# A change to a kernel

A Trainium2 kernel in raw Bass. Each change is traced through the code before it is run; then its result is given, and at the end why.

## The kernel

This version passes the check below. Parts that the changes do not touch are left out, as marked.

~~~python
from contextlib import ExitStack
import concourse.bass as bass
from concourse import mybir
P = 128
ALU = mybir.AluOpType
ACT = mybir.ActivationFunctionType
AX = mybir.AxisListType
F32 = mybir.dt.float32
BF16 = mybir.dt.bfloat16
I32 = mybir.dt.int32
U32 = mybir.dt.uint32
class Steps:
    def __init__(self, eng, sem, base=0):
        self.eng, self.sem, self.base, self.n = eng, sem, base, 0
    def __call__(self, ins):
        self.n += 1
        ins.then_inc(self.sem, 1)
        self.eng.wait_ge(self.sem, self.base + self.n)
# ... lines 19 to 24 left out
    def __init__(self, eng, sem, lanes, base=0):
        self.eng, self.sem, self.base, self.n = eng, sem, base, 0
        self.last = [0] * lanes
# ... lines 28 to 31 left out
        self.last[lane] = self.n
# ... lines 33 to 35 left out
def staggered(eng, count, depth, stages, turn=2):
# ... lines 37 to 42 left out
def wait(eng, sem, value):
    if not (isinstance(value, int) and value <= 0):
        eng.wait_ge(sem, value)
def over(ap, n):
    return ap.unsqueeze(2).to_broadcast([ap.shape[0], ap.shape[1], n])
def row_sums(nc, lanes, parts):
    tt = nc.vector.tensor_tensor
# ... lines 50 to 65 left out
    for l, _ in each:
        lanes.join(l)
def square_sums(nc, lanes, parts):
    tt = nc.vector.tensor_tensor
# ... lines 70 to 81 left out
    for l, _, _, _ in each:
        lanes.join(l)
def exact_root(nc, step, a, y, w):
    tt, ts, stt = nc.vector.tensor_tensor, nc.vector.tensor_scalar, nc.vector.scalar_tensor_tensor
# ... lines 86 to 103 left out
def first_weights(nc, w, C, E, ctx):
    K = C // P
    sb = lambda name, shape: ctx.enter_context(nc.sbuf_tensor(name, shape, F32))
# ... lines 107 to 111 left out
    w_in = nc.alloc_semaphore(name="b_w_in")
    def load(eng):
        eng.dma_start(wr[:], w["Wr"].rearrange("(k p) e -> p k e", p=P)).then_inc(w_in, 16)
        eng.dma_start(br[:], w["br"].unsqueeze(0)).then_inc(w_in, 16)
        for dst, name in ((wq, "Wq"), (wk, "Wk"), (wv, "Wv")):
            eng.dma_start(dst[:], w[name].rearrange("(k p) n -> p k n", p=P)).then_inc(w_in, 16)
        for dst, name in ((bq, "bq"), (bk, "bk")):
            eng.dma_start(dst[:], w[name].rearrange("(k p) -> p k", p=P),
                          allow_slow_non_contiguous=True).then_inc(w_in, 16)
        eng.dma_start(bv[:], w["bv"].unsqueeze(0).to_broadcast([P, C])).then_inc(w_in, 16)
    return (wq, wk, wv, bq, bk, bv, wr, br, w_in), load
def norm_and_project(nc, x_dram, xn_dram, mask_dram, kbias_dram, w, shared, load_ahead, qs_dram, ks_dram, vs_dram, ffn_dram, B, T, C, HEADS,
                     HV, ctx):
    sb = lambda name, shape, dt=F32: ctx.enter_context(nc.sbuf_tensor(name, shape, dt))
    ps = lambda name, shape, dt=F32: ctx.enter_context(nc.psum_tensor(name, shape, dt))
    sem = lambda name: nc.alloc_semaphore(name=name)
    K = C // P
    TT = 4
    CH = TT * P
    NT = B * T // P
    HT = NT // B
    N = B * T // CH
    NB = N // B
    D = C // HEADS
    E = w["Wr"].shape[1]
    SLOTS = 2
    NQ = vs_dram.shape[0] // B
    HQ = HEADS // NQ
# ... lines 140 to 145 left out
    q0 = sb("ln_q0", [P, 4, C])
# ... lines 147 to 150 left out
    SUM, NM, VAR, ROOT, REC, NSH, NSL, ZS, MASK = range(9)
# ... lines 152 to 176 left out
    chain, quotient_chain, sum_chain = sem("ln_chain"), sem("ln_quotient"), sem("ln_sum_chain")
# ... lines 178 to 198 left out
    with nc.Block() as block:
        @block.sync
        def _(sp):
# ... lines 202 to 218 left out
            def store(c):
                b, u = divmod(c, NB)
                for i in range(4):
                    sp.wait_ge(parts_ok, c * 4 + (i + 1))
                    dst = (qs_dram, ks_dram)[i // 2]
                    m = i % 2
                    hi, mid, lo = (parts[:, i, p:p + 1, :] for p in range(3))
                    dst = dst[:, :, u * CH:(u + 1) * CH][b * C + m * P:b * C + m * P + P]
                    if i < 2:
                        rows = ((0, 3, parts[:, i]), (3, 2, parts[:, i, 0:2]), (5, 1, hi))
                    else:
                        rows = ((0, 3, hi.to_broadcast([P, 3, CH])), (3, 2, mid.to_broadcast([P, 2, CH])), (5, 1, lo))
# ... lines 231 to 248 left out
            HB = kbias_dram.shape[0] // B
            for b in range(B):
                dst = kbias_dram[b * HB:(b + 1) * HB].rearrange("h (t p) -> t h p", p=P)
                sp.dma_start(dst, kb[b * HT:(b + 1) * HT].unsqueeze(1).to_broadcast([HT, HB, P])).then_inc(stored, 16)
            sp.wait_ge(stored, 16 * (N + 1 + B))
            sp.wait_ge(va_out, 16 * NQ * N)
# ... lines 255 to 259 left out
        def _(pool):
# ... lines 261 to 266 left out
            nc.gpsimd.memset(va[:, :, :, D:D + 1], 1.0).then_inc(va_set, 1)
            def low(t0):
                for t in (t0, t0 + 1):
                    pool.wait_ge(nhi_ok, t + 1)
                    nc.gpsimd.tensor_tensor(lo[:, t % 4, :], q0[:, t % 4, :], hi[:, t % 4, :], ALU.subtract).then_inc(nlo_ok, 1)
            def last_part(c):
                for i in range(4):
                    pool.wait_ge(mid_ok, c * 4 + (i + 1))
                    nc.gpsimd.tensor_tensor(parts[:, i, 2, :], r[:, i, :], parts[:, i, 1, :], ALU.subtract).then_inc(parts_ok, 1)
# ... lines 276 to 284 left out
        def _(pe):
            pe.wait_ge(ident_ok, 1)
            def turn(n):
# ... lines 288 to 357 left out
        def _(act):
# ... lines 359 to 365 left out
            def quotient(t0):
                for t in (t0, t0 + 1):
                    act.wait_ge(root_ok, t // HT + 1)
                    wait(act, xn_ok, t - 3)
                    nc.scalar.activation(q0[:, t % 4, :], c_[:, t, :], ACT.Copy, scale=st[:, REC, t:t + 1]).then_inc(quot_ok, 1)
# ... lines 371 to 374 left out
            def take(c):
# ... lines 376 to 384 left out
            def hidden(c):
                b = c // NB
# ... lines 387 to 394 left out
            def take_values(c):
                if c == 0:
                    act.wait_ge(va_set, 1)
                wait(act, va_out, c * (16 * NQ))
                for i in range(2):
                    act.wait_ge(vb_ok, c * 2 + (i + 1))
                    nc.scalar.activation(va[:, 2 * i:2 * i + 2, :, 0:D], vb[:, i].rearrange("p t (h d) -> p t h d", d=D),
# ... lines 402 to 411 left out
            for c in range(N):
                take(c)
# ... lines 414 to 424 left out
        def _(dve):
            step = Steps(dve, chain)
# ... lines 427 to 437 left out
            def variances(b):
                of = [slice(i * HT // 2, (i + 1) * HT // 2) for i in range(2)]
                square_sums(nc, sums, [(acc[:, q], sq[:, o], st[:, SUM, q]) for q, o in zip(quarters[b], of)])
                ts(st[:, VAR, half[b]], st[:, SUM, half[b]], 1.0 / C, 1e-5, ALU.mult, ALU.add).then_inc(var_ok, 1)
            def roots(b):
# ... lines 443 to 446 left out
                step(nc.vector.reciprocal(st[:, REC, s], st[:, ROOT, s]))
                step(ts(st[:, 9, s], st[:, ROOT, s], 4097.0, None, ALU.mult))
                step(tt(st[:, 10, s], st[:, 9, s], st[:, ROOT, s], ALU.subtract))
                step(tt(st[:, NSH, s], st[:, 10, s], st[:, 9, s], ALU.subtract))
                stt(st[:, NSL, s], st[:, NSH, s], -1.0, st[:, ROOT, s], ALU.mult, ALU.subtract).then_inc(root_ok, 1)
                dve.wait_ge(root_ok, b + 1)
            def quotient(t0):
                pair = [(i, t0 + i, (t0 + i) % 4) for i in range(2)]
                for i, t, b in pair:
                    dve.wait_ge(quot_ok, t + 1)
                    ts(hi[:, b, :].bitcast(I32), q0[:, b, :].bitcast(I32), -4096, None,
# ... lines 458 to 469 left out
                for i, t, b in pair:
                    lanes.join(i)
                    stt(x[:, t, :], pr[:, i, :], st[:, REC, t:t + 1], q0[:, b, :], ALU.mult, ALU.add).then_inc(xn_ok, 1)
# ... lines 473 to 480 left out
            def split(c):
                for i in range(4):
                    dve.wait_ge(hi_ok, c * 4 + (i + 1))
                    wait(dve, parts_ok, (c - 1) * 4 + i + 1 if c else 0)
                    tt(r[:, i, :], qf[:, i, :], parts[:, i, 0, :], ALU.subtract).then_inc(r_ok, 1)
            def biased(c):
                wait(dve, va_ok, c * 2)
                for i in range(2):
                    dve.wait_ge(pv_ok, c * 4 + (i + 1))
                    tt(vb[:, i], pv[:, i], bv[:].unsqueeze(1).to_broadcast([P, 2, C]), ALU.add).then_inc(vb_ok, 1)
            def output(c):
                b = c // NB
                if c % NB == 0:
# ... lines 494 to 498 left out
                for i in range(2):
                    dve.wait_ge(pv_ok, c * 4 + (2 + i + 1))
                    stt(fo[:, c % 2, 2 * i:2 * i + 2, :], pv[:, i], 0.5,
                        b2h[:, b:b + 1, :].to_broadcast([P, 2, C]), ALU.mult, ALU.add).then_inc(fo_ok, 1)
# ... lines 503 to 514 left out
            for c in range(N):
                if c == NB:
# ... lines 517 to 523 left out
                elif c == 1:
                    variances(1)
                elif c == 2:
                    roots(1)
                elif c == N - 2:
                    zero_sums(0)
                elif c == N - 1:
# ... lines 531 to 535 left out
            dve.wait_ge(turned, 1)
            ts(kb[:], pg[0:NT, 0:P], -1.0, 2.0 ** 32, ALU.add, ALU.mult).then_inc(kb_ok, 1)
def attention(nc, qs_dram, ks_dram, vs_dram, kbias_dram, mask_dram, att_dram, slots_dram, B, T, C, HEADS, HV, ctx):
    sb = lambda name, shape, dt=F32: ctx.enter_context(nc.sbuf_tensor(name, shape, dt))
    ps = lambda name, shape, dt=F32: ctx.enter_context(nc.psum_tensor(name, shape, dt))
    sem = lambda name: nc.alloc_semaphore(name=name)
    D = C // HEADS
    HQ = 4
    NQ = B * HEADS // HQ
    QB = 512
    NB = T // QB
    KT = T // P
    R0, R1 = 6 * D + 1, 6 * D + 4
    NEG = -2.0 ** 32
    BF16_ONES = 0x3F803F80
# ... lines 551 to 558 stand in the diff
    for qb in range(NB):
        d = 4 * qb
        for kt in range(d):
            groups.append((qb, [(kt, 0, 512, 0)]))
        groups.append((qb, [(d, 0, 512, 0)]))
        groups.append((qb, [(d + 1, 128, 384, 0), (d + 3, 384, 128, 384)]))
        groups.append((qb, [(d + 2, 256, 256, 0)]))
    NG, N1 = len(groups), len(first)
    ends = [i for i, f in enumerate(first) if f[2] + f[3] == (f[1] + 1) * P]
# ... lines 568 to 602 stand in the diff
    prob = sb("c_prob", [P, NP, HQ, QB])
    osb = sb("c_osb", [P, QB])
    idf = sb("c_idf", [P, P])
    idb = sb("c_idb", [P, P], BF16)
    negk = sb("c_negk", [P, P], BF16)
    cut = sb("c_cut", [P, W1])
    spare = sb("c_spare", [P, 2, W1])
# ... lines 610 to 617 stand in the diff
    pf = ps("c_pf", [P, NF, W1])
    pst = ps("c_pst", [P, NS, QB])
    po = ps("c_po", [P, QB])
    pm = ps("c_pm", [P, QB])
    qk_in = [sem(f"c_qk_in{h}") for h in range(HQ)]
    v_in = [sem(f"c_v_in{i}") for i in range(2)]
    mask_in = sem("c_mask_in")
    const_p = sem("c_const_p")
    const_v = sem("c_const_v")
    score_ok = sem("c_score_ok")
    exp_ok = sem("c_exp_ok")
    values_ok = sem("c_values_ok")
    first_ok = sem("c_first_ok")
    max_ok = sem("c_max_ok")
    split_ok = sem("c_split_ok")
    mturn_ok = sem("c_mturn_ok")
    mtake_ok = sem("c_mtake_ok")
    rows_in = sem("c_rows_in")
    take_ok = sem("c_take_ok")
    turn_ok = sem("c_turn_ok")
    att_ok = sem("c_att_ok")
    chain = sem("c_chain")
    chain2 = sem("c_chain2")
    att_out = sem("c_att_out")
    spare_ok = sem("c_spare_ok")
    NZ, XW = 24, slots_dram.shape[1]
    NSLOT = slots_dram.shape[0] // P
    TOP_K = 4
# ... lines 646 to 656 stand in the diff
            def load(m, s):
                for hh in range(HQ):
                    h = m * HQ + hh
                    sp.dma_start(qa[0:6 * D, s, hh, :], qs_dram[bass.ds(h * (6 * D), 6 * D)]).then_inc(qk_in[hh], 16)
                    sp.dma_start(ka[0:6 * D, s, hh, :], ks_dram[bass.ds(h * (6 * D), 6 * D)]).then_inc(qk_in[hh], 16)
# ... lines 662 to 686 stand in the diff
            nc.gpsimd.memset(idb[:], 0.0)
            nc.gpsimd.memset(cut[:], 0.0)
            nc.gpsimd.memset(negk[:], 0.0).then_inc(const_p, 1)
            pool.wait_ge(const_p, 1)
            for t in (idf, idb):
                nc.gpsimd.affine_select(out=t[:], in_=t[:], compare_op=ALU.not_equal, fill=1.0, base=0,
                                        pattern=[[-1, P]], channel_multiplier=1)
            nc.gpsimd.affine_select(out=cut[:, W1 - P:], in_=cut[:, W1 - P:], compare_op=ALU.is_ge, fill=NEG, base=0,
                                    pattern=[[-1, P]], channel_multiplier=1)
            nc.gpsimd.affine_select(out=negk[:], in_=negk[:], compare_op=ALU.is_ge, fill=NEG, base=0,
                                    pattern=[[1, P]], channel_multiplier=-1).then_inc(const_p, 1)
            pool.wait_ge(const_p, 2)
            nc.gpsimd.memset(ka[6 * D:].rearrange("p a b t -> p (a b t)").bitcast(U32), BF16_ONES).then_inc(const_v, 1)
            pool.wait_ge(const_v, 2)
            nc.gpsimd.memset(zero[:], 0.0).then_inc(zero_ok, 1)
            pool.wait_ge(zero_ok, 1)
            for g in range(NSLOT // NZ):
                if g:
                    pool.wait_ge(filled, 16 * g)
                nc.gpsimd.iota(zero[:].bitcast(I32)[:, :, C:C + 1], pattern=[[P, NZ], [1, 1]], base=B * T * TOP_K + g * NZ * P,
                               channel_multiplier=1).then_inc(zero_ok, 1)
                pool.wait_ge(zero_ok, g + 2)
                pool.dma_start(slots_dram.rearrange("(n p) c -> p n c", p=P)[:, g * NZ:(g + 1) * NZ, :], zero[:]).then_inc(filled, 16)
            for n in range(NQ):
                pool.wait_ge(att_ok, n * NB + NB)
                pool.dma_start(att_dram[:, n:n + 1], att[:, n:n + 1]).then_inc(att_out, 16)
            pool.wait_ge(att_out, 16 * NQ)
            pool.wait_ge(filled, 16 * (NSLOT // NZ))
        @block.tensor
# ... lines 716 to 790 stand in the diff
            nc.vector.memset(mx[:], 0.0).then_inc(const_v, 1)
# ... lines 792 to 844 stand in the diff
    ps = lambda name, shape, dt=F32: ctx.enter_context(nc.psum_tensor(name, shape, dt))
    sem = lambda name: nc.alloc_semaphore(name=name)
    K, TT = C // P, 4
    CH = TT * P
    NCH = T // CH
    NQ = 4
    G = sb("d_gamma", [P, C])
    Bt = sb("d_beta", [P, C])
    ident = sb("d_ident", [P, P])
    chunk_view = lambda t: t[:].rearrange("p a b -> p (a b)").rearrange("p (s t c) -> p s t c", s=2, t=TT)
    x, ff, x1, y1 = (chunk_view(t) for t in spare)
    xn = sb("d_xn", [P, 2, TT, C])
    at = sb("d_at", [P, 2, NQ, TT, C // NQ])
    o = sb("d_o", [P, 2, TT, C])
# ... lines 859 to 861 left out
    NR, E = prob.shape[1], prob.shape[2]
    NP = C // 32
    L = T // M
# ... lines 865 to 879 left out
    chain = [sem(f"d_chain{i}") for i in range(4)]
# ... lines 881 to 885 left out
    turn_ok = sem("d_turn_ok")
    x1_out = [sem(f"d_x1_out{i}") for i in range(2)]
    y1_out = [sem(f"d_y1_out{i}") for i in range(2)]
    N, DEPTH = B * NCH, 6
    place = lambda a, u, s: a.rearrange("(n p) c -> p n c", p=P)[:, bass.ds((u + s * NCH) * TT, TT), :]
    with nc.Block() as block:
        @block.sync
        def _(sp):
            sp.dma_start(G[:], gamma.unsqueeze(0).to_broadcast([P, C])).then_inc(w_in, 16)
            sp.dma_start(Bt[:], beta.unsqueeze(0).to_broadcast([P, C])).then_inc(w_in, 16)
            sp.dma_start(w[:], wqkv.rearrange("(k p) n -> p k n", p=P)).then_inc(wp_in, 16)
            sp.dma_start(rw[:], router_w.rearrange("(k p) e -> p k e", p=P)).then_inc(wp_in, 16)
            def load_attention(n, u, s):
                wait(sp, o_ok, n - 1)
                sp.dma_start(xn[:, s], place(xn_dram, u, s)).then_inc(in_ok[s], 16)
                for q in range(NQ):
                    sp.dma_start(at[:, s, q], att_dram[:, s * NQ + q, bass.ds(u * TT, TT), :]).then_inc(in_ok[s], 16)
# ... lines 903 to 913 left out
        def _(pool):
# ... lines 915 to 919 left out
            def add_beta(n, u, s):
                pool.wait_ge(gm_ok, n + 1)
                nc.gpsimd.tensor_tensor(o[:, s], o[:, s], Bt[:].unsqueeze(1).to_broadcast([P, TT, C]),
# ... lines 923 to 925 left out
        def _(act):
            def root(i):
                def body(n, u, s):
                    act.wait_ge(var_ok[i], n + 1)
                    nc.scalar.activation(rt[:, i, s], va[:, i, s], ACT.Sqrt).then_inc(root_ok[i], 1)
                return body
            def take(n, u, s):
                act.wait_ge(turn_ok, n + 1)
# ... lines 934 to 936 left out
            def take_queries(n, u, s):
                for i in range(2):
                    act.wait_ge(pq_ok, n * 4 + (i + 1))
                    nc.scalar.activation(QT[:, s * K + i, bass.ds(u * CH, CH)], pq[:, i, :], ACT.Copy,
                                         scale=0.25).then_inc(q_ok, 1)
            def take_values(n, u, s):
                for i in range(2):
                    act.wait_ge(pv_ok, n * 2 + (i + 1))
                    dst = V1[:, s, :, bass.ds(u * TT + 2 * i, 2), :].rearrange("p q t e -> p t q e")
                    nc.scalar.copy(dst, pv[:, i].rearrange("p t (q e) -> p t q e", q=NP)).then_inc(v_ok, 1)
# ... lines 947 to 952 left out
            staggered(act, N, DEPTH, [(5, take_queries), (2, root(1)), (0, root(0)), (2, store),
                                      (5, take_values), (4, take), (4, store_normed)])
# ... lines 955 to 958 left out
            nc.scalar.activation(prob[:], pl[:], ACT.Sigmoid).then_inc(prob_ok, 1)
        @block.tensor
        def _(pe):
            pe.wait_ge(id_ok, 1)
            def turn(n, u, s):
# ... lines 964 to 968 left out
                mm.then_inc(turn_ok, 1)
            def products(n, u, s):
# ... lines 971 to 989 left out
                for t in range(TT):
                    for k in range(K):
                        mm = nc.tensor.matmul(pl[:, bass.ds((u + s * NCH) * TT + t, 1), :][:, 0], xs[:, s, k, t * P:(t + 1) * P],
# ... lines 993 to 995 left out
            staggered(pe, N, DEPTH, [(4, turn), (5, products)])
        @block.vector
        def _(dve):
            dve.wait_ge(w_in, 32)
            tt, ts = nc.vector.tensor_tensor, nc.vector.tensor_scalar
            def steps(i, n, per_chunk):
                return Steps(dve, chain[i], n * per_chunk)
            def statistics(step, src, i, s, eps):
# ... lines 1004 to 1009 left out
                tt(diff, me, mo, ALU.subtract)
# ... lines 1011 to 1015 left out
            def normalise(step, src, dst, i, s, n):
# ... lines 1017 to 1036 left out
            def normed_attention(n, u, s):
                normalise(steps(1, n, 5), o[:, s], o[:, s], 0, s, n).then_inc(normed, 1)
                dve.wait_ge(normed, n + 1)
                tt(o[:, s], o[:, s], G[:].unsqueeze(1).to_broadcast([P, TT, C]), ALU.mult).then_inc(gm_ok, 1)
# ... lines 1041 to 1048 left out
            def second_norm(n, u, s):
                wait(dve, turn_ok, n - 1)
                wait(dve, y1_out[s], u * 16)
                normalise(steps(3, n, 5), x1[:, s], y1[:, s], 1, s, n).then_inc(y1_ok, 1)
            def take_products(n, u, s):
                for i in range(4):
# ... lines 1055 to 1057 left out
                    else:
                        dve.wait_ge(pq_ok, n * 4 + (i + 1))
                        src = pq[:, i % 2, :]
                        nc.vector.tensor_copy(KT[:, s * K + i - 2, bass.ds(u * CH, CH)], src).then_inc(k_ok, 1)
                    dst = (QL, KL)[i // 2][:, s * K + i % 2, bass.ds(u * (CH // L), CH // L)]
# ... lines 1063 to 1065 left out
def landmarks(nc, QL, KL, qbd, KS, kb, KTb, Vb, VTb, T, M, D, NPR, ctx):
    sb = lambda name, shape, dt=F32: ctx.enter_context(nc.sbuf_tensor(name, shape, dt))
    ps = lambda name, shape, dt=F32: ctx.enter_context(nc.psum_tensor(name, shape, dt))
    sem = lambda name: nc.alloc_semaphore(name=name)
# ... lines 1070 to 1077 left out
    mx, sm, cm = (sb(f"l_{n}", [P, NPR]) for n in ("mx", "sm", "cm"))
# ... lines 1079 to 1081 left out
    chain, chain_p = sem("l_chain"), sem("l_chain_p")
# ... lines 1083 to 1085 left out
    tt, ts = nc.vector.tensor_tensor, nc.vector.tensor_scalar
    with nc.Block() as block:
        @block.gpsimd
        def _(pool):
# ... lines 1090 to 1094 left out
            nc.gpsimd.affine_select(out=hm[:], in_=hm[:], compare_op=ALU.is_ge, fill=0.0, base=D - 1,
                                    pattern=[[D, H8]], channel_multiplier=-1).then_inc(hm_ok, 1)
# ... lines 1097 to 1122 left out
        def _(act):
            act.wait_ge(d_ok, 1)
            nc.scalar.activation(e2[:], d2[:], ACT.Exp).then_inc(e_ok, 1)
# ... lines 1126 to 1130 left out
        def _(dve):
# ... lines 1132 to 1141 left out
            tt(d2[:], p2[:], over(mx[:], M), ALU.subtract).then_inc(d_ok, 1)
# ... lines 1143 to 1145 left out
            tt(e2[:], e2[:], over(sm[:], M), ALU.mult).then_inc(k2_ok, 1)
# ... lines 1147 to 1156 left out
def kernel3(nc, qbd, KT, V1, tbd, e_bias, comb, rank, picked, GR, TOPG, TOPK, SCALE, T, M, NPR, ctx):
    sb = lambda name, shape, dt=F32: ctx.enter_context(nc.sbuf_tensor(name, shape, dt))
    ps = lambda name, shape, dt=F32: ctx.enter_context(nc.psum_tensor(name, shape, dt))
    sem = lambda name: nc.alloc_semaphore(name=name)
    NT = T // P
    HT = T // 2
# ... lines 1163 to 1184 left out
    NR, E = comb.shape[1], comb.shape[2]
    EG = E // GR
# ... lines 1187 to 1191 left out
    chain, r_in, picked_ok = sem("r_chain"), sem("r_in"), sem("r_picked_ok")
    DEPTH = 4
    with nc.Block() as block:
# ... lines 1195 to 1216 left out
        def _(pe):
# ... lines 1218 to 1228 left out
            def turn(n, bm, r):
# ... lines 1230 to 1237 left out
            def values(n, bm, r):
# ... lines 1239 to 1268 left out
        def _(dve):
# ... lines 1270 to 1272 left out
            groups = sc[:].rearrange("p t (g i) -> p t g i", i=EG)
# ... lines 1274 to 1292 left out
            def count(val, n, items):
                for i0 in items:
                    for after in (True, False):
                        part = []
# ... lines 1297 to 1347 left out
            def divide(n, bm, r):
# ... lines 1349 to 1357 left out
                dst = tbd[:, bass.ds(n, 1), :][:, 0]
# ... lines 1359 to 1365 left out
def inverse(nc, KTb, Vb, VTb, tbd, W, comb, rank, picked, place, share, owner, rows_dram, xrows, slots_dram, early, TOPK, NPR, ITERS,
            ctx):
    sb = lambda name, shape, dt=F32: ctx.enter_context(nc.sbuf_tensor(name, shape, dt))
    ps = lambda name, shape, dt=F32: ctx.enter_context(nc.psum_tensor(name, shape, dt))
    sem = lambda name: nc.alloc_semaphore(name=name)
    NG, M = NPR // 4, VTb.shape[2]
    two = [slice(h * M, (h + 1) * M) for h in range(2)]
    At, X = (sb(f"i_{n}", [P, NPR, M]) for n in ("At", "X"))
# ... lines 1374 to 1376 left out
    NR, E = comb.shape[1], comb.shape[2]
    NT = owner.shape[1]
    C = xrows.shape[2] - 16
    chain = sem("r_chain2")
# ... lines 1381 to 1387 left out
    full, ends, start = (sb(f"r_{n}", [P, E]) for n in ("full", "ends", "start"))
    one_e = sb("r_one_e", [P, E])
    by = sb("r_by", [P, NR, E])
    placef = sb("r_placef", [P, TOPK, NR])
    before = sb("r_before", [1, NT, E])
# ... lines 1393 to 1395 left out
    pm = ps("i_pm", [P, 2 * NG, 4 * P])
# ... lines 1397 to 1399 left out
    rows_in = [sem(f"r_rows_in{i}") for i in range(2)]
    with nc.Block() as block:
# ... lines 1402 to 1443 left out
        def _(pe):
            def iteration(it):
                plan = ((KTb, Vb), (Vb, KTb), (At, X), (At, X), (VTb, B3), (B3, VTb))
# ... lines 1447 to 1474 left out
            for n in range(NPR):
                for h in two:
                    mm = nc.tensor.matmul(pm[h, 0, n * 32:(n + 1) * 32], VTb[h, n, :], tbd[h, n, :], start=True, stop=True,
                                          tile_position=(h.start, h.start))
# ... lines 1479 to 1554 left out
def kernel1(nc, QT, KS, W, wproj, x1_dram, x2_dram, load_ahead, place, xrows, slots_dram, early, B, T, C, M, D, ctx):
    sb = lambda name, shape, dt=F32: ctx.enter_context(nc.sbuf_tensor(name, shape, dt))
    ps = lambda name, shape, dt=F32: ctx.enter_context(nc.psum_tensor(name, shape, dt))
    sem = lambda name: nc.alloc_semaphore(name=name)
# ... lines 1559 to 1561 left out
    NT = T // P
    N, DEPTH = B * NT, 8
# ... lines 1564 to 1571 left out
    mx, sm, rs = (sb(f"k_{n}", [P, 2, H]) for n in ("mx", "sm", "rs"))
# ... lines 1573 to 1578 left out
    po = ps("k_po", [P, 512])
    id0, id_ok, hm_ok, w_in, kbd_ok, chain_p, max_ok, sum_ok = (
# ... lines 1581 to 1587 left out
    at = lambda a, n, u, s: a.rearrange("(n p) c -> n p c", p=P)[bass.ds(u + s * NT, 1)][0]
    with nc.Block() as block:
        @block.sync
        def _(sp):
            sp.dma_start(wp[:], wproj.rearrange("(k p) n -> p k n", p=P)).then_inc(w_in, 16)
            load_ahead(sp)
            def load(n, u, s):
                wait(sp, x2_ok, n - 1)
                sp.dma_start(x1[:, s], at(x1_dram, n, u, s)).then_inc(x_in[s], 16)
# ... lines 1597 to 1628 left out
        def _(pe):
# ... lines 1630 to 1642 left out
            def turn(n, u, s):
# ... lines 1644 to 1648 left out
            def values(n, u, s):
# ... lines 1650 to 1703 left out
def expert_weights(nc, gw, uw, dw, sgw, suw, sdw, C, I, E, NSH, ctx):
    sb = lambda name, shape: ctx.enter_context(nc.sbuf_tensor(name, shape, F32))
    gu = sb("x_gu", [P, C // P, E + NSH, 2 * I])
    d = sb("x_d", [P, E + NSH, C])
    w_in = nc.alloc_semaphore(name="x_w_in")
    def load(eng):
        for e0, n, gs, us, ds in ((0, E, gw, uw, dw), (E, NSH, sgw, suw, sdw)):
            for k in range(C // P):
                eng.dma_start(gu[:, k, e0:e0 + n, 0:I], gs[k * P:(k + 1) * P]).then_inc(w_in, 16)
                eng.dma_start(gu[:, k, e0:e0 + n, I:2 * I], us[k * P:(k + 1) * P]).then_inc(w_in, 16)
            eng.dma_start(d[:, e0:e0 + n, :], ds).then_inc(w_in, 16)
    return gu, d, w_in, load
def experts(nc, turned_dram, gu, d, w_in, share, owner, y4_space, acc_space, slots_dram, parts_dram, x2_dram, out_dram, N, C, I, E, NSH,
            TOPK, ctx):
    sb = lambda name, shape, dt=F32: ctx.enter_context(nc.sbuf_tensor(name, shape, dt))
    sem = lambda name: nc.alloc_semaphore(name=name)
    K, CH, TT = C // P, 512, 4
    NCH, NR = N // CH, N // P
    NS = owner.shape[1]
# ... lines 1723 to 1739 left out
    ps = ctx.enter_context(nc.psum_tensor("x_ps", [P, 8, CH], F32))
    pg = ps[:, 0:4].rearrange("p (s i) n -> p s i n", i=2)
    py = ps[:, 4:8].rearrange("p (s b) (t c) -> p s (b t) c", s=2, c=C)
# ... lines 1743 to 1759 left out
    NQ = NCH * NSH
    with nc.Block() as block:
# ... lines 1762 to 1898 left out
        def _(dve):
# ... lines 1900 to 1926 left out
            def add_residual(c):
# ... lines 1928 to 1931 left out
                for i in range(2):
                    at = slice(2 * i, 2 * i + 2)
# ... lines 1934 to 1950 left out
def two_layers(nc, x, Wq, bq, Wk, bk, Wv, bv, gamma, beta, Wr, br, W1, b1, W2, b2, w_qkv, w_proj, router_wT, e_bias,
               gate_w, up_w, down_w, sh_gate_w, sh_up_w, sh_down_w, out):
    B, T, C = x.shape
    N = B * T
    HEADS, HV = 16, 32
    DA = C // HEADS
    NQ = B * HEADS // 4
# ... lines 1958 to 1960 left out
    I = gate_w.shape[2]
# ... lines 1962 to 1971 left out
    att = dram("s_att", [P, NQ, T // P, 4 * DA])
# ... lines 1973 to 1981 left out
    rows = lambda a: a.rearrange("c s t -> (c s) t")
# ... lines 1983 to 2042 left out
    I = a['L1_ffn_gate_w'].shape[1]
# ... lines 2044 to 2060 left out
~~~

## The check

Each version is built for the chip and then run in the instruction-level simulator with its race detector on. The run must end, and the outputs must be finite and agree with the reference within bounds. A version can fail by a data race, a semaphore race, a deadlock, NaN or inf, wrong values, a read of memory that it has not written, or a refusal by the build. The simulator fills memory that was never written with NaN and refuses most reads of bytes that still belong to an earlier tile.

## Change 1, to the kernel above

~~~diff
--- before.py
+++ after.py
@@ -551,8 +551,8 @@
     W1 = 512
     NF, NS = 3, 3
     first = []
-    for hh in range(HQ):
-        for qt in range(KT):
+    for qt in range(KT):
+        for hh in range(HQ):
             for i, k0 in enumerate(range(0, (qt + 1) * P, W1)):
                 first.append((hh, qt, k0, min(W1, (qt + 1) * P - k0), i))
     groups = []
@@ -568,35 +568,46 @@
     last = [max(g for g in range(NG) if groups[g][0] == qb) for qb in range(NB)]
     LAG, NP = 2, 3
     assert NG % NP == 0
-    FROM, TO = 2, NG - 3
     cost1 = [f[3] + 64 for f in first]
     width = [sum(p[2] for p in g[1]) + 64 for g in groups]
-    def plan(with_first):
-        steps, done, spent, passed = [], 0, 0, 0
-        for g in range(NG):
+    done_at = [max(i for i, f in enumerate(first) if f[1] // 4 == qb) for qb in range(NB)]
+    def lead(s):
+        return min(0.52, 0.21 + 0.6 * s)
+    def plan():
+        steps, done, spent, passed, waiting = [], 0, 0.0, 0.0, []
+        def first_steps(due):
+            nonlocal done, spent
+            while done < NQ * N1 and spent + cost1[done % N1] / sum(cost1) / 2 <= due:
+                m, i = divmod(done, N1)
+                steps.append(("first", m, i, 0))
+                spent += cost1[i] / sum(cost1)
+                done += 1
+                if i in done_at:
+                    steps.append(("max", m, done_at.index(i), 0))
+                    waiting.append((len(steps), m, done_at.index(i)))
+        for j in range(NQ * NG + LAG + 1):
+            n, g = divmod(j, NG)
             for hh in range(HQ):
-                steps.append(("score", g, hh))
-                if with_first and FROM <= g < TO:
-                    passed += width[g]
-                    due = sum(cost1) * passed / (HQ * sum(width[FROM:TO]))
-                    while done < N1 and spent + cost1[done] / 2 <= due:
-                        steps.append(("first", done, 0))
-                        spent += cost1[done]
-                        done += 1
-            if with_first and g == TO:
-                steps.append(("max", 0, 0))
-            if with_first and g == TO + 1:
-                steps.append(("rows", 0, 0))
-            if g >= LAG:
-                steps.append(("values", g - LAG, 0))
-                if g - LAG in last:
-                    steps.append(("take", last.index(g - LAG), 0))
-            if g >= LAG + 1 and g - LAG - 1 in last:
-                steps.append(("turn", last.index(g - LAG - 1), 0))
-        assert done == (N1 if with_first else 0)
-        steps += [("values", g, 0) for g in range(NG - LAG, NG)] + [("take", NB - 1, 0), ("turn", NB - 1, 0)]
+                if n < NQ:
+                    first_steps(passed + lead(passed))
+                if waiting and (len(steps) >= waiting[0][0] + 6 or n == NQ):
+                    _, m, qb = waiting.pop(0)
+                    steps.append(("rows", m, qb, 0))
+                if n < NQ:
+                    steps.append(("score", n, g, hh))
+                    passed += width[g] / sum(width) / HQ
+            if LAG <= j < NQ * NG + LAG:
+                vn, vg = divmod(j - LAG, NG)
+                steps.append(("values", vn, vg, 0))
+                if vg in last:
+                    steps.append(("take", vn, last.index(vg), 0))
+            if j >= LAG + 1:
+                tn, tg = divmod(j - LAG - 1, NG)
+                if tg in last:
+                    steps.append(("turn", tn, last.index(tg), 0))
+        assert done == NQ * N1 and not waiting
         return steps
-    prologue = [("first", i, 0) for i in range(N1)] + [("max", 0, 0), ("rows", 0, 0)]
+    steps = plan()
     qa = sb("c_qa", [P, 2, HQ, T], BF16)
     ka = sb("c_ka", [P, 2, HQ, T], BF16)
     vh = sb("c_vh", [P, 2, KT, HQ, HV])
@@ -610,8 +621,8 @@
     mx = sb("c_mx", [P, HQ, KT, T // W1])
     nm = sb("c_nm", [P, HQ, KT])
     nr = sb("c_nr", [P, HQ, KT])
-    msp = sb("c_msp", [P, HQ, 3, KT], BF16)
-    mT = sb("c_mT", [6 * KT, 2, P], BF16)
+    msp = sb("c_msp", [P, HQ, 3, 4], BF16)
+    mT = sb("c_mT", [12 * HQ, P], BF16)
     maskq = sb("c_maskq", [P, NQ, KT])
     rec = sb("c_rec", [P, 4, HQ])
     att = sb("c_att", [P, NQ, KT, HQ * D])
@@ -646,11 +657,6 @@
     zero = sb("c_zero", [P, NZ, XW])
     zero_ok, filled = sem("c_zero_ok"), sem("c_filled")
     pmb = pm[:].bitcast(BF16)
-    def quads(eng, body):
-        for n in range(NQ):
-            body(n, n % 2, plan(n < NQ - 1), n // 2)
-    def beside(n, steps):
-        return n + 1 if ("max", 0, 0) in steps else n
     with nc.Block() as block:
         @block.sync
         def _(sp):
@@ -662,25 +668,23 @@
                     sp.dma_start(ka[6 * D:6 * D + 1, s, hh, :],
                                  kbias_dram[bass.ds(m * HQ + hh, 1)]).then_inc(qk_in[hh], 16)
                 sp.dma_start(vh[:, s], vs_dram[bass.ds(m, 1)][0]).then_inc(v_in[s], 16)
-            def rows(m, s):
-                sp.wait_ge(mtake_ok, m + 1)
+            def rows(m, qb):
+                sp.wait_ge(mtake_ok, m * NB + qb + 1)
                 for hh in range(HQ):
-                    r = (hh % 2) * 3 * KT
-                    sp.dma_start(qa[R0:R1, s, hh, :].rearrange("c (t n) -> c t n", n=P),
-                                 mT[r:r + 3 * KT, hh // 2, :]).then_inc(rows_in, 16)
+                    sp.dma_start(qa[R0:R1, m % 2, hh, qb * QB:(qb + 1) * QB].rearrange("c (t n) -> c t n", n=P),
+                                 mT[12 * hh:12 * hh + 12, :]).then_inc(rows_in, 16)
             for n in range(NQ):
                 b = n * HQ // HEADS
                 sp.dma_start(maskq[:, n], mask_dram[:, b * KT:(b + 1) * KT]).then_inc(mask_in, 16)
             sp.wait_ge(const_v, 2)
             load(0, 0)
-            rows(0, 0)
-            def body(n, s, steps):
-                if n:
-                    sp.wait_ge(values_ok, n * NG)
-                load(n + 1, 1 - s)
-                rows(n + 1, 1 - s)
-            for n in range(NQ - 1):
-                body(n, n % 2, plan(True))
+            load(1, 1)
+            for kind, n, a, hh in steps:
+                if kind == "rows":
+                    rows(n, a)
+                elif kind == "values" and a == NG - 1 and n + 2 < NQ:
+                    sp.wait_ge(values_ok, (n + 1) * NG)
+                    load(n + 2, n % 2)
         @block.gpsimd
         def _(pool):
             nc.gpsimd.memset(idf[:], 0.0)
@@ -716,75 +720,69 @@
         def _(pe):
             pe.wait_ge(const_p, 2)
             pe.wait_ge(const_v, 2)
-            def first_step(m, s, i):
-                hh, qt, k0, kn, _ = first[i]
-                if qt == 0:
-                    pe.wait_ge(qk_in[hh], m * 48 + 48)
-                wait(pe, max_ok, m * N1 + max(i - (NF - 1), 0))
-                nc.tensor.matmul(pf[:, i % NF, 0:kn], qa[0:R0, s, hh, qt * P:(qt + 1) * P], ka[0:R0, s, hh, k0:k0 + kn],
-                                 start=True, stop=True).then_inc(first_ok, 1)
-            def run(n, m, s, sm, steps, turn):
-                for kind, a, hh in steps:
-                    if kind == "first":
-                        first_step(m, sm, a)
-                    elif kind == "rows":
-                        pe.wait_ge(split_ok, m + 1)
-                        if n is not None:
-                            pe.wait_ge(att_ok, n * NB + (NB - 1))
-                        for i in range(2):
-                            mm = nc.tensor.transpose(pmb[0:6 * KT, i * P:(i + 1) * P],
-                                                     msp[:, 2 * i:2 * i + 2].rearrange("p h c t -> p (h c t)"), idb[:])
-                        mm.then_inc(mturn_ok, 1)
-                    elif kind == "score":
-                        if a == 0 and hh == 0:
-                            pe.wait_ge(rows_in, n * 64 + 64)
-                        qb, pieces = groups[a]
-                        u = a * HQ + hh
-                        wait(pe, exp_ok, n * (NG * HQ) + max(u - (NS - 1), 0))
-                        for kt, q0, qn, at in pieces:
-                            diag = kt >= 4 * qb
-                            mm = nc.tensor.matmul(pst[:, u % NS, at:at + qn], ka[0:R1, s, hh, kt * P:(kt + 1) * P],
-                                                  qa[0:R1, s, hh, qb * QB + q0:qb * QB + q0 + qn],
-                                                  start=True, stop=not diag)
-                            if diag:
-                                mm = nc.tensor.matmul(pst[:, u % NS, at:at + P], idb[:], negk[:], start=False, stop=True)
-                        mm.then_inc(score_ok, 1)
-                    elif kind == "values":
-                        qb, pieces = groups[a]
-                        if a == 0:
-                            pe.wait_ge(v_in[s], turn * 16 + 16)
-                        if a == 0 or groups[a - 1][0] != qb:
-                            wait(pe, take_ok, n * NB + qb)
-                        pe.wait_ge(exp_ok, n * (NG * HQ) + (a + 1) * HQ)
-                        for kt, q0, qn, at in pieces:
-                            for h in range(HQ):
-                                mm = nc.tensor.matmul(po[HV * h:HV * h + HV, q0:q0 + qn], vh[:, s, kt, h, :],
-                                                      prob[:, a % NP, h, at:at + qn], start=(kt == 0),
-                                                      stop=(a in last and kt == pieces[-1][0]),
-                                                      tile_position=(0, HV * h))
-                        mm.then_inc(values_ok, 1)
-                    elif kind == "turn":
-                        pe.wait_ge(take_ok, n * NB + (a + 1))
-                        wait(pe, att_ok, n * NB + a)
-                        pe.wait_ge(mtake_ok, (m if a == NB - 1 else n) + 1)
-                        for t in range(4):
-                            mm = nc.tensor.transpose(pm[:, t * P:(t + 1) * P], osb[:, t * P:(t + 1) * P], idf[:])
-                        mm.then_inc(turn_ok, 1)
-            run(None, 0, 0, 0, prologue, 0)
-            quads(pe, lambda n, s, steps, turn: run(n, beside(n, steps), s, 1 - s, steps, turn))
+            turns = rows = 0
+            for kind, n, a, hh in steps:
+                s = n % 2
+                if kind == "first":
+                    fh, qt, k0, kn, _ = first[a]
+                    i = n * N1 + a
+                    if qt == 0:
+                        pe.wait_ge(qk_in[fh], n * 48 + 48)
+                    wait(pe, max_ok, i - (NF - 1))
+                    nc.tensor.matmul(pf[:, i % NF, 0:kn], qa[0:R0, s, fh, qt * P:(qt + 1) * P], ka[0:R0, s, fh, k0:k0 + kn],
+                                     start=True, stop=True).then_inc(first_ok, 1)
+                elif kind == "rows":
+                    pe.wait_ge(split_ok, n * NB + a + 1)
+                    wait(pe, att_ok, turns)
+                    nc.tensor.transpose(pmb[0:12 * HQ, 0:P], msp[:].rearrange("p h c t -> p (h c t)"), idb[:]).then_inc(mturn_ok, 1)
+                    rows += 1
+                elif kind == "score":
+                    qb, pieces = groups[a]
+                    if hh == 0 and (a == 0 or groups[a - 1][0] != qb):
+                        pe.wait_ge(rows_in, (n * NB + qb + 1) * 64)
+                    u = (n * NG + a) * HQ + hh
+                    wait(pe, exp_ok, u - (NS - 1))
+                    for kt, q0, qn, at in pieces:
+                        diag = kt >= 4 * qb
+                        mm = nc.tensor.matmul(pst[:, u % NS, at:at + qn], ka[0:R1, s, hh, kt * P:(kt + 1) * P],
+                                              qa[0:R1, s, hh, qb * QB + q0:qb * QB + q0 + qn],
+                                              start=True, stop=not diag)
+                        if diag:
+                            mm = nc.tensor.matmul(pst[:, u % NS, at:at + P], idb[:], negk[:], start=False, stop=True)
+                    mm.then_inc(score_ok, 1)
+                elif kind == "values":
+                    qb, pieces = groups[a]
+                    if a == 0:
+                        pe.wait_ge(v_in[s], n // 2 * 16 + 16)
+                    if a == 0 or groups[a - 1][0] != qb:
+                        wait(pe, take_ok, n * NB + qb)
+                    pe.wait_ge(exp_ok, (n * NG + a + 1) * HQ)
+                    for kt, q0, qn, at in pieces:
+                        for h in range(HQ):
+                            mm = nc.tensor.matmul(po[HV * h:HV * h + HV, q0:q0 + qn], vh[:, s, kt, h, :],
+                                                  prob[:, a % NP, h, at:at + qn], start=(kt == 0),
+                                                  stop=(a in last and kt == pieces[-1][0]),
+                                                  tile_position=(0, HV * h))
+                    mm.then_inc(values_ok, 1)
+                elif kind == "turn":
+                    pe.wait_ge(take_ok, n * NB + (a + 1))
+                    wait(pe, att_ok, turns)
+                    wait(pe, mtake_ok, rows)
+                    for t in range(4):
+                        mm = nc.tensor.transpose(pm[:, t * P:(t + 1) * P], osb[:, t * P:(t + 1) * P], idf[:])
+                    mm.then_inc(turn_ok, 1)
+                    turns += 1
         @block.scalar
         def _(act):
-            def body(n, s, steps, turn):
-                for kind, g, hh in steps:
-                    if kind != "score":
-                        continue
-                    u = g * HQ + hh
-                    w = sum(p[2] for p in groups[g][1])
-                    act.wait_ge(score_ok, n * (NG * HQ) + (u + 1))
-                    if hh == 0:
-                        wait(act, values_ok, n * NG + g - (NP - 1))
-                    nc.scalar.activation(prob[:, g % NP, hh, 0:w], pst[:, u % NS, 0:w], ACT.Exp).then_inc(exp_ok, 1)
-            quads(act, body)
+            for kind, n, g, hh in steps:
+                if kind != "score":
+                    continue
+                u = (n * NG + g) * HQ + hh
+                w = sum(p[2] for p in groups[g][1])
+                act.wait_ge(score_ok, u + 1)
+                if hh == 0:
+                    wait(act, values_ok, n * NG + g - (NP - 1))
+                nc.scalar.activation(prob[:, g % NP, hh, 0:w], pst[:, u % NS, 0:w], ACT.Exp).then_inc(exp_ok, 1)
         @block.vector
         def _(dve):
             nc.vector.memset(qa[6 * D:].rearrange("p a b t -> p (a b t)").bitcast(U32), BF16_ONES)
@@ -792,53 +790,47 @@
             dve.wait_ge(mask_in, 16 * NQ)
             dve.wait_ge(const_v, 2)
             tt = nc.vector.tensor_tensor
-            def mask_of(n):
-                return maskq[:, n] if isinstance(n, int) else maskq[:, bass.ds(n, 1)][:, 0]
-            def run(n, m, s, steps):
-                for kind, a, hh in steps:
-                    if kind == "first":
-                        fh, qt, k0, kn, part = first[a]
-                        dve.wait_ge(first_ok, m * N1 + (a + 1))
-                        if k0 + kn == (qt + 1) * P:
-                            j = ends.index(a)
-                            if j >= 2:
-                                dve.wait_ge(max_ok, m * N1 + ends[j - 2] + 1)
-                            nc.vector.tensor_tensor_reduce(spare[:, j % 2, 0:kn], pf[:, a % NF, 0:kn], cut[:, W1 - kn:], 1.0, 0.0,
-                                                           ALU.add, ALU.max, mx[:, fh, qt, part:part + 1]).then_inc(max_ok, 1)
-                        else:
-                            nc.vector.tensor_reduce(mx[:, fh, qt, part:part + 1], pf[:, a % NF, 0:kn], AX.X,
-                                                    ALU.max).then_inc(max_ok, 1)
-                    elif kind == "max":
-                        dve.wait_ge(max_ok, m * N1 + N1)
-                        step = Steps(dve, chain, m * 5)
-                        step(nc.vector.tensor_reduce(nm[:], mx[:], AX.X, ALU.max))
-                        step(nc.vector.tensor_scalar(nm[:], nm[:], 0.0, -1.0, ALU.max, ALU.mult))
-                        step(nc.vector.tensor_copy(msp[:, :, 0, :], nm[:]))
-                        step(tt(nr[:], nm[:], msp[:, :, 0, :], ALU.subtract))
-                        step(nc.vector.tensor_copy(msp[:, :, 1, :], nr[:]))
-                        tt(msp[:, :, 2, :], nr[:], msp[:, :, 1, :], ALU.subtract).then_inc(split_ok, 1)
-                    elif kind == "rows":
-                        dve.wait_ge(mturn_ok, m + 1)
-                        wait(dve, rows_in, m * 64)
-                        nc.vector.tensor_copy(mT[:], pmb[0:6 * KT, 0:2 * P].rearrange("p (i n) -> p i n", i=2)).then_inc(mtake_ok, 1)
-                    elif kind == "take":
-                        dve.wait_ge(values_ok, n * NG + (last[a] + 1))
-                        wait(dve, turn_ok, n * NB + a)
-                        nc.vector.tensor_copy(osb[:], po[:]).then_inc(take_ok, 1)
-                    elif kind == "turn":
-                        dve.wait_ge(turn_ok, n * NB + (a + 1))
-                        step = Steps(dve, chain2, n * (3 * NB) + 3 * a)
-                        o = pm[:].rearrange("p (t h e) -> p t h e", t=4, h=HQ)
-                        step(nc.vector.tensor_scalar(rec[:], o[:, :, :, D], 1e-30, None, ALU.max))
-                        step(nc.vector.reciprocal(rec[:], rec[:]))
-                        qm = mask_of(n)[:, a * 4:a * 4 + 4]
-                        step(tt(rec[:], rec[:], over(qm, HQ), ALU.mult))
-                        dst = att[:, bass.ds(n, 1)] if not isinstance(n, int) else att[:, n:n + 1]
-                        dst = dst[:, 0, a * 4:a * 4 + 4, :].rearrange("p t (h d) -> p t h d", d=D)
-                        tt(dst, o[:, :, :, 0:D], rec[:].unsqueeze(3).to_broadcast([P, 4, HQ, D]),
-                           ALU.mult).then_inc(att_ok, 1)
-            run(None, 0, 0, prologue)
-            quads(dve, lambda n, s, steps, turn: run(n, beside(n, steps), s, steps))
+            for kind, n, a, hh in steps:
+                if kind == "first":
+                    fh, qt, k0, kn, part = first[a]
+                    i = n * N1 + a
+                    dve.wait_ge(first_ok, i + 1)
+                    if k0 + kn == (qt + 1) * P:
+                        j = n * len(ends) + ends.index(a)
+                        if j >= 2:
+                            dve.wait_ge(max_ok, (j - 2) // len(ends) * N1 + ends[(j - 2) % len(ends)] + 1)
+                        nc.vector.tensor_tensor_reduce(spare[:, j % 2, 0:kn], pf[:, i % NF, 0:kn], cut[:, W1 - kn:], 1.0, 0.0,
+                                                       ALU.add, ALU.max, mx[:, fh, qt, part:part + 1]).then_inc(max_ok, 1)
+                    else:
+                        nc.vector.tensor_reduce(mx[:, fh, qt, part:part + 1], pf[:, i % NF, 0:kn], AX.X,
+                                                ALU.max).then_inc(max_ok, 1)
+                elif kind == "max":
+                    dve.wait_ge(max_ok, n * N1 + done_at[a] + 1)
+                    step = Steps(dve, chain, (n * NB + a) * 5)
+                    of = slice(4 * a, 4 * a + 4)
+                    step(nc.vector.tensor_reduce(nm[:, :, of], mx[:, :, of, :], AX.X, ALU.max))
+                    step(nc.vector.tensor_scalar(nm[:, :, of], nm[:, :, of], 0.0, -1.0, ALU.max, ALU.mult))
+                    step(nc.vector.tensor_copy(msp[:, :, 0, :], nm[:, :, of]))
+                    step(tt(nr[:, :, of], nm[:, :, of], msp[:, :, 0, :], ALU.subtract))
+                    step(nc.vector.tensor_copy(msp[:, :, 1, :], nr[:, :, of]))
+                    tt(msp[:, :, 2, :], nr[:, :, of], msp[:, :, 1, :], ALU.subtract).then_inc(split_ok, 1)
+                elif kind == "rows":
+                    dve.wait_ge(mturn_ok, n * NB + a + 1)
+                    wait(dve, rows_in, (n * NB + a) * 64)
+                    nc.vector.tensor_copy(mT[:], pmb[0:12 * HQ, 0:P]).then_inc(mtake_ok, 1)
+                elif kind == "take":
+                    dve.wait_ge(values_ok, n * NG + (last[a] + 1))
+                    wait(dve, turn_ok, n * NB + a)
+                    nc.vector.tensor_copy(osb[:], po[:]).then_inc(take_ok, 1)
+                elif kind == "turn":
+                    dve.wait_ge(turn_ok, n * NB + (a + 1))
+                    step = Steps(dve, chain2, n * (3 * NB) + 3 * a)
+                    o = pm[:].rearrange("p (t h e) -> p t h e", t=4, h=HQ)
+                    step(nc.vector.tensor_scalar(rec[:], o[:, :, :, D], 1e-30, None, ALU.max))
+                    step(nc.vector.reciprocal(rec[:], rec[:]))
+                    step(tt(rec[:], rec[:], over(maskq[:, n, a * 4:a * 4 + 4], HQ), ALU.mult))
+                    dst = att[:, n, a * 4:a * 4 + 4, :].rearrange("p t (h d) -> p t h d", d=D)
+                    tt(dst, o[:, :, :, 0:D], rec[:].unsqueeze(3).to_broadcast([P, 4, HQ, D]), ALU.mult).then_inc(att_ok, 1)
 def join_and_project(nc, x_dram, xn_dram, att_dram, ffn_dram, gamma, beta, x1_dram, rows_dram, turned_dram, wqkv, router_w, QT, KT,
                      V1, QL, KL, prob, spare, B, T, C, M, ctx):
     sb = lambda name, shape, dt=F32: ctx.enter_context(nc.sbuf_tensor(name, shape, dt))
~~~

### Trace

1. The diff in order.
   - `first`: loop order becomes qt outer, hh inner.
   - `plan`: one global step list with `done_at`, `lead` and `waiting`. It emits first/max/rows per (quad, query block).
   - Buffers: `msp` becomes [P, HQ, 3, 4] and `mT` becomes [48, P].
   - `quads` and `beside` are removed.
   - Sync: `rows` per block on `mtake_ok` and `rows_in`. `load(0, 0)` and `load(1, 1)` come at the start, later loads after `values_ok`.
   - Tensor: `pf` slots count over all quads; the waits on `max_ok`, `split_ok`, `att_ok`, `rows_in`, `exp_ok` and `mtake_ok` are rewritten.
   - Scalar: same work with flat counts.
   - Vector: max per block, `mx`, `nm`, `nr`, `msp`, `mT`, `chain` and `chain2`.

2. Sizes. The left-out lines do not print T. With C=256 and T=2048, D=16, R0=97, R1=100, KT=16, NB=4 and NQ=8. `groups` has 24+12=36 entries, divisible by NP=3. `first` has 4·4·(1+2+3+4)=160 entries and `ends` has 64. These sizes illustrate the counts; the semaphore targets below are literal in the code.

3. Does each score block find its rows already scheduled? `cost1` shares accumulate to 0.077, 0.269, 0.577 and 1.0 per block. `width` shares accumulate to 0.075, 0.266, 0.575 and 1.0.
   - First trip: due is 0.21, so block 0 finishes, its max is emitted, more than six firsts follow, and rows(0,0) precedes score(0,0).
   - Block 1's max comes when 0.21+1.6p reaches 0.2656, at j=1 hh=1 (p=0.0365). Its rows comes at j=1 hh=3. Its first score is j=3.
   - Block 2: p is about 0.227 against 0.266. Block 3: p is about 0.49 against 0.575.
   - In later quads the lead is 0.52, so every max comes earlier.
   The order holds.

4. Can a second max overwrite `msp` before PE has transposed it? The closest maxes are 0.077 of a quad apart, more than six hh trips, while rows follows within about three trips. On DVE the order is max, rows, max, and rows does `dve.wait_ge(mturn_ok, n * NB + a + 1)`. That closes the reuse of `msp`, and of `nr`, whose last read gives `split_ok`, which PE waits on before that transpose.

5. Shapes. `msp` flattens to 48 columns with row 12·hh + 4·c + t. The DMA takes `mT[12 * hh:12 * hh + 12, :]`, 12 rows of 128, into 3×4×128 elements of `qa`. Counts and order agree. The transpose output, 48 partitions by 128 bf16, fits `pm`'s bank.

6. `mT` and `rows_in`. The copy for block k waits for `rows_in` at 64k, and the DMAs of block k wait for `mtake_ok` at k+1. Only one batch of four DMAs is in flight, and PE waits for the full 64(k+1). Their target is met only by that batch.

7. `pm` is shared by rows and turn. Rows waits `att_ok` at `turns`; turn waits `mtake_ok` at `rows` as well as `att_ok`. Each PE write follows the previous DVE read.

8. `pf` slots. Global step i waits `max_ok` ≥ i−2, so step i−3 is read before i%3 is rewritten. At the quad edge i=160 waits 158, which covers i=157. `spare`: with j=64, (j−2)=62 gives `ends[62]+1` in quad 0; the reordered `ends` still ascend. Both close.

9. `prob` and `pst`. Score u waits exp u−2; exp of group g waits values up to g−2; values are scheduled two groups late. At j=3 the exp needs values 0, issued at j=2. There is no cycle.

10. Does a later load overwrite a live slot? `load(n + 2, n % 2)` waits `values_ok` at (n+1)·36. Those values follow all exps, and so all scores, of quad n. Firsts of n+2 start near p=n+1.48 while the load step sits near n+1.05, so no deadlock arises there either.

11. Initial loads. `load(m, s)` sends, per head, three DMAs with `.then_inc(qk_in[hh], 16)`, 48 in all, on a semaphore indexed by head only. The old sequence was `load(0, 0)`, then `rows(0, 0)`, whose `sp.wait_ge(mtake_ok, m + 1)` could pass only after all the firsts, hence after every `qk_in` had reached 48. Only then did the loop call `load(n + 1, 1 - s)`.
    The new sequence is `load(0, 0)` then `load(1, 1)` with nothing between. For head 0, six DMAs may be in flight with a total of 96.

12. Which increments can meet the PE wait? For n=0, qt=0, PE does `pe.wait_ge(qk_in[fh], n * 48 + 48)`, that is 48. Load 0 supplies 48, but so could a mixture such as 40 from load 0 and 8 from load 1. The question is whether one SP queue orders them. The Trainium skill's "DMA: Bandwidth & Descriptors" says completion is not FIFO per issuing engine, and that two in-flight DMAs sharing one semaphore can let a later one's early increments satisfy the earlier one's wait. Therefore 48 does not prove that `qa[0:96, 0, 0]`, `ka` and the bias row have landed. No other wait stands between: `const_p` and `const_v` concern memsets and `affine_select`s, and `max_ok` concerns DVE. The ambiguity is real on head 0's first wait and on the other three heads'.

13. Is the ambiguity confined to the start? Load 2 waits for values 36. Quad 1's firsts began near p=0.48 and waited for 96 on each head, so loads 0 and 1 are complete before load 2. Later loads repeat that. `v_in[s]` is indexed by slot: loads 0 and 1 use different semaphores, so it closes.

14. Remaining DVE places. `max` waits `n * N1 + done_at[a] + 1`, and block-complete indices are consecutive in the new `first` order, so all `mx` parts of that block are written; unused parts hold the memset's 0. `chain` base advances five per max with five `step` calls, and `chain2` three with three. Each is exact.

15. Weighing. The step order, slots and shared PSUM close. The one fault is in `qk_in`: with `load(1, 1)` unordered against the waits for 48, different increments can satisfy the same wait. This is present on every schedule as an unordered increment and is met at the very first attention matmul. The reads of `qa`/`ka` it would expose are a consequence, so a semaphore race is the expected first report, ahead of a data race.

Verdict before the run: it fails with a semaphore race (chance of passing: 5 in 100).

### Result

The version failed with a semaphore race.

~~~text
SemaphoreRace: SP (I-2986) increments semaphore 150:c_qk_in0 from 48 to 64 and is not ordered after PE (I-3313)'s wait for it >= 48, which can be met by SP (I-2973) (incremented it to 16), SP (I-2974) (incremented it to 32), SP (I-2975) (incremented it to 48) and also by SP (I-2974) (incremented it to 32), SP (I-2975) (incremented it to 48) and this update: on hardware the wait may pass after either.
~~~

## Trying a fix

Step 12 found this fault. I-2973 to I-2975 are the three head-0 DMAs of `load(0, 0)`, giving `c_qk_in0` its 48; I-2986, 48 to 64, is head 0's first DMA of `load(1, 1)`. A repair must order it after those three.

~~~diff
--- before.py
+++ after.py
@@ -679,4 +679,6 @@
             sp.wait_ge(const_v, 2)
             load(0, 0)
+            for hh in range(HQ):
+                sp.wait_ge(qk_in[hh], 48)
             load(1, 1)
             for kind, n, a, hh in steps:
~~~

SP issues `load(1, 1)` only after all four heads hold 48, so every later increment follows those that PE's wait for 48 counts. The awaited DMAs are already issued and need nothing from other engines, so no cycle arises, and no semaphore or memory is added. Load 2 follows PE's waits for 96 through `values_ok`. The remaining risk is a hidden race in the shared `pm` or `msp`, whose closure leans partly on DVE's in-order completion. Chance of passing: 86 in 100.

The patched version passed the check.

The run confirms, in the simulator and not on a chip, that the four SP waits for 48 remove the race and bring no deadlock. They cure the fault: 48 can now be met only by load 0's increments. What is given up is the overlap of `load(1, 1)` with load 0's `qa` and `ka` DMAs; head 0 of load 1 waits even for head 3 of load 0. The new plan stays whole. The `pm` and `msp` risk did not show. The sentence that a repair must order I-2986 after those three DMAs was too strict: ordering it after PE's wait for 48 would also remove the race, and so would a semaphore of its own for each slot's loads.

## Why change 1 failed

Before the change, `rows(0, 0)` stood between the two loads, and its wait on `mtake_ok` could pass only after all quad-0 first matmuls had waited for their `qk_in`.

The rule stands in the message and in the Trainium skill's "DMA: Bandwidth & Descriptors": completion is not FIFO per issuing engine, so two DMAs in flight on one semaphore can meet the earlier one's wait early. An increment that the wait does not count is safe when it is ordered after the wait, or after the increments that the wait counted.

That page reports stale reads of this kind on trn2, so a chip could be harmed too: PE could read `qa` or `ka` before they land. This was not run.

The trace in hindsight. The forecast of a semaphore race was right, and by the real cause. Steps 11 and 12 decided it. Step 13 rightly confined the fault to loads 0 and 1, and cleared `v_in[s]` because it is indexed by slot. Step 4's distance of more than six `hh` trips between the closest maxes is false: by step 3's own counts, the maxes of blocks 0 and 1 in quad 0 fall in the first and sixth trips, five apart. `rows(0, 0)` falls in the first trip, so the order max, rows, max still holds. Step 2's T=2048, C=256 and eight quads rest on shapes not printed, but the verdict does not need them. The patched version keeps the new plan and the `mT`, `msp`, `pf` and `pm` handling, so its run found no fault in what steps 3 to 10 and 14 closed, in the simulator only; the message itself confirms only the `qk_in` fault.

To carry over. When a change issues a second DMA load earlier, look for the removed wait that used to separate it from the first, and check whether both increment one semaphore whose wait asks only for the first load's total. If they do, check whether anything else still orders the second load's increments after that wait, or after the increments that it counted.
